# A change to a kernel

A Trainium2 kernel in raw Bass. Each change is traced through the code before it is run; then its result is given, and at the end why.

## The inputs

From the reference program:

~~~python
kernel_name = 'mk_gnn_resnorm_d4_gnn_r32_60a571'
~~~

The reference program's inputs, by name, type and shape:

~~~text
x: float32 [3125, 256]
src: int32 [53125]
dst: int32 [53125]
edge_weight: float32 [53125]
L0_gnn_W: float32 [256, 256]
L0_gnn_b: float32 [256]
L1_gnn_W_rel: float32 [256, 256]
L1_gnn_b_rel: float32 [256]
L1_gnn_W_root: float32 [256, 256]
L2_gnn_W: float32 [4, 256, 64]
L2_gnn_att: float32 [4, 128]
L3_gnn_W: float32 [256, 256]
L3_gnn_b: float32 [256]
~~~

## The kernel

This version passes the check below. Parts that the changes do not touch are left out, as marked.

~~~python
from collections import namedtuple
from contextlib import ExitStack
import numpy as np
import concourse.bass as bass
from concourse import mybir
ALU = mybir.AluOpType
ACT = mybir.ActivationFunctionType
AX_X = mybir.AxisListType.X
F32 = mybir.dt.float32
BF16 = mybir.dt.bfloat16
I32 = mybir.dt.int32
I16 = mybir.dt.int16
P = 128
# ... lines 14 to 17 left out
DEPTH = 4
BIG = 1e30
# ... lines 20 to 22 left out
PAN = 4
NPAN = P // PAN
HALF = NPAN // 2
QUAD = 4
PAIR = 2
QUADS = NPAN // QUAD
HQ = QUADS // 2
HP = HALF // PAIR
# ... lines 31 to 42 left out
def gnn_program(nc, x, src, dst, edge_weight, w0, b0, w_rel, b_rel, w_root, w_att, att, w3, b3, out):
    N, D = x.shape
    E = src.shape[0]
    H, _, F = w_att.shape
# ... lines 47 to 50 left out
    NT = -(-N // P)
# ... lines 52 to 57 left out
    MOST = -(-ROWS // (P // GRAN)) + 1
    assert FULL * EP * KC + REST * KC == E and 0 < REST < EP
    assert GROUPS > 2 * SLOTS and SLOTS % 2 and NPAD - N >= WIN and D == 2 * P
    assert 0 < TAIL <= COLS - GRAN and DEAD * GRAN + P <= P * COLS + GRAN and N < NOWHERE and NT * PAN <= 128 and DLO * DHI >= N and DB * HALF == COLS
    FH = F + 1
    PARTS = 3
    ZG = H * FH + H + H * PARTS // 2
    ES, ED = H * FH, H * FH + H
# ... lines 66 to 76 left out
    before = [sum(b.cnt for b in blocks[0:q]) for q in range(len(blocks) + 1)]
# ... lines 78 to 84 left out
        after, q = {}, first
# ... lines 86 to 123 left out
    ctx = ExitStack()
    with ctx:
        def sb(name, shape, dt=F32):
            return ctx.enter_context(nc.sbuf_tensor(name, shape, dt))
        def sem(name):
            return ctx.enter_context(nc.semaphore(name))
# ... lines 130 to 162 left out
        dinv = sb("dinv", [P, NT])
# ... lines 164 to 189 left out
        xnT = sb("xnT", [P, 2, 2, P])
# ... lines 191 to 199 left out
            def carve(parts, *dims, dt=F32):
                n = int(np.prod(dims))
                words = n if dt in (F32, I32) else -(-n // 2)
                v = whole[0:parts, at[0]:at[0] + words]
                at[0] += words
                if dt != F32:
                    v = v.bitcast(dt)[:, 0:n]
                if len(dims) > 1:
                    names = "abcdef"[:len(dims)]
                    v = v.rearrange(f"p ({' '.join(names)}) -> p {' '.join(names)}", **dict(zip(names, dims)))
                return v
            return carve
        carve = carver(big1)
        y0p = carve(P, NT, 3, D, dt=BF16)
        ac = carve(P, NT, P, dt=BF16)
        carve = carver(big1)
# ... lines 216 to 237 left out
        carve = carver(big1)
        rows1 = carve(P, 2 * TEN, D)
        hot1 = carve(P, 2, TEN, P)
        src_l1 = [carve(P, TEN, dt=I32) for _ in range(LISTS)]
        dst_l1 = [carve(P, TEN, dt=I32) for _ in range(LISTS)]
        w_l1 = [carve(P, TEN) for _ in range(LISTS)]
        rel1 = [carve(P, TEN) for _ in range(2)]
# ... lines 245 to 252 left out
        carve = carver(ring)
# ... lines 254 to 258 left out
        carve = carver(ring)
        stg = carve(P, SLOTS, H, P)
        carve = carver(ring)
        rows0 = carve(P, TEN, 3 * D, dt=BF16)
        iota2 = carve(P, P, PAIR, dt=BF16)
        digs = [carve(P, 5, HALF, dt=BF16) for _ in range(2)]
        raw = carve(NPAN, P, FIELDS, dt=BF16)
        off = carve(NPAN, P, dt=BF16)
        keep = carve(P, MOST)
        hot0 = carve(P, 2 * TEN // PAIR, P, PAIR, dt=BF16)
        src_l0 = [carve(P, TEN, dt=I32) for _ in range(LISTS)]
        dst_l0s = carve(P, LISTS * TEN, dt=I32)
        dst_l0 = [dst_l0s[:, j * TEN:(j + 1) * TEN] for j in range(LISTS)]
        first_node = carve(P, LAYER)
        rel0 = carve(P, TEN, dt=BF16)
        cur1 = carve(NPAN, 1, dt=I32)
        cur2 = carve(NPAN, 1, dt=I32)
        panel1 = carve(NPAN, 1)
        carve = carver(ring)
        carve(P, 2 * NPAD)
        zts = [carve(P, ZG)]
        carve = carver(work)
        oh = [(carve(P, HP, P, PAIR, dt=BF16), carve(P, HP, NT * PAN, PAIR, dt=BF16),
               carve(P, 3, HP, NT * PAN, PAIR, dt=BF16)) for _ in range(2)]
        carve = carver(work)
        ys = carve(P, DEPTH, D)
        within = carve(EP, GROUPS, KC)
        carve = carver(work)
        val = carve(EP, 3, HW, KC)
        prob = carve(EP, 2, KC, HW)
        pen = carve(EP, 3, WIN, KC)
        hot16 = carve(EP, SLOTS, KC, WIN, dt=BF16)
        idx = carve(EP, GROUPS, KC, dt=I32)
        hotT = carve(2 * WIN, PAIRS, EP, dt=BF16)
        vmax = carve(EP, HW)
        edw = carve(2 * WIN, SLOTS, 2, H * PARTS // 2)
        raw_lg = carve(EP, KC, H)
        zero_lg = carve(EP, KC, H)
        mg = carve(2 * WIN, 2)
        dm = carve(P, HW)
        resc = carve(P, 3, HW)
        zts.append(carve(P, ZG))
        banks = [ctx.enter_context(nc.psum_tensor(f"bank{i}", [P, 512], F32)) for i in range(8)]
        cnt_banks, w_banks, out_banks = banks[0:2], banks[2:4], banks[4:6]
        digT = banks[6][:, 0:P].bitcast(BF16)[:, 0:5 * NPAN].rearrange("p (f c) -> p f c", f=5)
        xnT_bank = banks[6][:, 2 * P:4 * P]
        rr_bank = banks[7]
        hotT_bank = banks[2][0:2 * WIN, :].bitcast(BF16)[:, 0:PAIRS * P].rearrange("p (c e) -> p c e", c=PAIRS)
        sum_banks = (banks[0], banks[1], banks[7])
        ed_bank, vmaxT_bank, mb_bank = banks[4], banks[5], banks[6]
        mnew = banks[3][:, 0:HW]
        ed_lg, leaky_lg, lg = (banks[3][0:EP, HW + j * KC * H:HW + (j + 1) * KC * H].rearrange("p (c h) -> p c h", c=KC)
                               for j in range(3))
        window = banks[3][0:EP, 320:320 + WIN]
        dense_bank, sparse_bank = out_banks
        sparse1_banks, sparse3_banks = banks[2:4], banks[0:2]
        granules = banks[7][0:1, 3 * NPAN:3 * NPAN + NT]
        s_pad = sem("s_pad")
        s_elist, s_starts = sem("s_elist"), sem("s_starts")
        rows_stored = [sem(f"rows_stored{v}") for v in range(3)]
        lists_loaded = [sem(f"lists_loaded{j}") for j in range(LISTS)]
        rows_landed = [sem(f"rows_landed{s}") for s in range(2 * TEN)]
        rel_ready, hot_made, chunk_done, pool_col = sem("rel_ready"), sem("hot_made"), sem("chunk_done"), sem("pool_col")
        ld_dst, ld_src, ld_ew, ld_dsti, ld_x, ld_wts = (sem(f"ld_{n}") for n in ("dst", "src", "ew", "dsti", "x", "wts"))
        s_const, s_dve = sem("s_const"), sem("s_dve")
        s_digits, s_dup = sem("s_digits"), sem("s_dup")
        s_gq, s_hist, s_histc, s_hT, s_colsum, s_colsumc, s_first, s_cur, s_nswb = (
            sem(f"s_{n}") for n in ("gq", "hist", "histc", "hT", "colsum", "colsumc", "first", "cur", "nswb"))
        s_srcs = sem("s_srcs")
        s_tab, s_flat, s_etab = sem("s_tab"), sem("s_flat"), sem("s_etab")
        s_gm, s_gmT, s_dg, s_bb, s_sweeps = (sem(f"s_{n}") for n in ("gm", "gmT", "dg", "bb", "sweeps"))
        s_onehots, s_cnt, s_deg, s_sqd, s_dinv = (sem(f"s_{n}") for n in ("onehots", "cnt", "deg", "sqd", "dinv"))
        s_wT, s_wTc, s_wz = sem("s_wT"), sem("s_wTc"), sem("s_wz")
        b_xT, b_xTc, b_h, b_y, b_p1, b_r1, b_p2, b_p3 = (
            sem(f"b_{n}") for n in ("xT", "xTc", "h", "y", "p1", "r1", "p2", "p3"))
        held = sem("held")
        c_gath, c_raw, c_next, c_off, c_T, c_dig, c_k, c_oh, c_quad, c_cnt, c_cev, c_wad, c_zero, c_dense = (
            sem(f"c_{n}") for n in ("gath", "raw", "next", "off", "T", "dig", "k", "oh", "quad", "cnt", "cev", "wad", "zero",
                                    "dense"))
        tiles = {n: sem(f"tile_{n}") for n in ("u", "mv", "std", "xn", "T", "xnT")}
        e0 = dict(tiles, base=0, **{n: sem(f"e0_{n}") for n in ("rr", "y", "res")})
        e1 = dict(tiles, base=NT, **{n: sem(f"e1_{n}") for n in ("dense", "z", "ed", "zc", "split", "res")})
        e2 = dict(tiles, base=2 * NT, **{n: sem(f"e2_{n}") for n in ("stg", "y", "z", "y3")})
        e3 = dict(tiles, base=3 * NT, **{n: sem(f"e3_{n}") for n in ("dense",)})
        a_loaded = [sem(f"a_loaded{s}") for s in range(4)]
        a_stored = [sem(f"a_stored{j}") for j in range(2)]
        z_stored = [sem(f"z_stored{j}") for j in range(2)]
        out_stored = [sem(f"out_stored{j}") for j in range(2)]
        z_ones = sem("z_ones")
        acc_clear, cleared, edw_clear, half_read = sem("acc_clear"), sem("cleared"), sem("edw_clear"), sem("half_read")
        y = {n: sem(f"L2_{n}") for n in (
            "slot_free", "hot_ready", "added", "based", "moved", "relok", "pen_ready", "hotT_ps", "hotT_ready", "ed_ps", "lg",
            "val_ready", "vmax_ready", "vmaxT", "mg_ready", "mb", "mnew_ready", "dm_ready", "rm_ready",
            "shifted", "resc_ready", "prob_ready", "accmul")}
        gathered = rows_landed[2 * TEN - SLOTS:]
        idx_ready = sem("L2_idx_ready")
        edw_loaded = [sem(f"L2_edw_loaded{s}") for s in range(SLOTS)]
# ... lines 356 to 359 left out
        for step in range(NT + 3):
            for j, begin in enumerate((5, 8, 12)):
                while step >= begin and taken3[j] <= step - 5 and len(blocks3[step]) < PAIR:
# ... lines 363 to 368 left out
        def tile_cols(t):
            return bass.ds(t * P, P)
# ... lines 371 to 388 left out
        block = ctx.enter_context(nc.Block())
        @block.sync
        def _(sp):
            sp.wait_ge(s_pad, 1)
            def edges(a, d, extra, loaded):
                whole = bass.AP(d.tensor, d.offset, [[COLS, P - 1], [1, COLS + extra]])
# ... lines 395 to 423 left out
            sp.dma_start(etab[:, :], bass.AP(flat.tensor, 0, [[GRAN * FIELDS, ROWS + 1], [1, P * FIELDS]])).then_inc(s_etab, 16)
# ... lines 425 to 428 left out
            for b in range(0, NT, 5):
                sp.wait_ge(b_p3, b + 5)
                sp.dma_start(y0tab[b * P:(b + 5) * P, :].rearrange("(t p) f -> p t f", p=P),
                             y0p[:, b:b + 5].rearrange("p t j f -> p t (j f)")).then_inc(rows_stored[0], 16)
# ... lines 433 to 437 left out
            def lists(q):
                b, j = blocks[q], q % LISTS
                start = sp.value_load(starts[0:1, b.tile:b.tile + 1], min_val=0, max_val=CAP)
                with sp.Fori(0, nswb) as r:
# ... lines 442 to 445 left out
                    def load(to, table):
                        part = table[bass.ds(edge, P * b.wide)].rearrange("(p j) -> p j", j=b.wide)[:, b.at:b.at + b.cnt]
                        sp.dma_start(to[j][:, 0:b.cnt], part).then_inc(lists_loaded[j], 16)
# ... lines 449 to 512 left out
            with sp.Fori(0, nsw) as r:
                sp.wait_ge(y["based"], r + 1)
                sp.sem_inc(held, 1)
                for g in range(GROUPS):
# ... lines 517 to 519 left out
                    for j in range(2):
                        sp.dma_start(edw[j * WIN:(j + 1) * WIN, s, j, :], ztab[bass.ds(base, WIN), ED:ZG]).then_inc(edw_loaded[s], 16)
# ... lines 522 to 532 left out
            def store_out(t):
# ... lines 534 to 536 left out
                sp.dma_start(out[t * P:t * P + n, :], xnT[0:n, m % 2].rearrange("p k n -> p (k n)")).then_inc(
# ... lines 538 to 553 left out
        def _(pool):
            G = nc.gpsimd
            G.iota(ident[:], [[1, P]], base=0, channel_multiplier=-1, allow_small_or_imprecise_dtypes=True)
            G.iota(iota2, [[1, P], [0, PAIR]], base=0, channel_multiplier=0,
# ... lines 558 to 571 left out
            def edge_rows(col, i):
# ... lines 573 to 575 left out
                G.tensor_copy(cur1, cur[:, bass.ds(col, 1)]).then_inc(pool_col, 1)
                G.tensor_copy(panel1, panel[:, bass.ds(col, 1)]).then_inc(pool_col, 1)
                pool.wait_ge(pool_col, 3 * i + 2)
                pool.sem_inc(held, 1)
                G.indirect_dma_start(out=raw.rearrange("p e f -> p (e f)"), out_offset=None, in_=etab[:, :],
                                     in_offset=bass.IndirectOffsetOnAxis(ap=cur1[:, 0:1], axis=0)).then_inc(c_gath, 16)
# ... lines 582 to 584 left out
                G.tensor_copy(cur[:, bass.ds(col, 1)], cur2).then_inc(c_next, 1)
                pool.wait_ge(c_gath, i * 16 + 16)
                pool.sem_inc(held, 1)
                G.tensor_scalar(off, raw[:, :, PID].bitcast(I16), panel1[:, 0:1], 256.0, ALU.is_equal,
                                ALU.mult).then_inc(c_off, 1)
                pool.wait_ge(c_off, i + 1)
                G.tensor_tensor(raw[:, :, CODE], raw[:, :, CODE], off, ALU.add).then_inc(c_raw, 1)
            def gathers(q):
                b, j = blocks[q], q % LISTS
                with pool.Fori(0, nswb) as r:
# ... lines 595 to 598 left out
                    for c in range(b.cnt):
                        s = slot_of(q, c)
                        if q < LAYER:
                            pool.wait_ge(chunk_done, slot0_free(nswb, q, c, r))
                            pool.sem_inc(held, 1)
                            G.indirect_dma_start(
                                out=rows0[:, s, :], out_offset=None, in_=y0tab[:, :],
                                in_offset=bass.IndirectOffsetOnAxis(ap=src_l0[j][:, c:c + 1], axis=0)).then_inc(rows_landed[s], 16)
                        else:
                            G.indirect_dma_start(
                                out=rows1[:, s, :], out_offset=None, in_=(y1tab if q < 2 * LAYER else y3tab)[:, :],
                                in_offset=bass.IndirectOffsetOnAxis(ap=src_l1[j][:, c:c + 1], axis=0)).then_inc(rows_landed[s], 16)
# ... lines 611 to 645 left out
            with pool.Fori(0, nsw) as r:
                for g in range(GROUPS):
                    s = g % SLOTS
                    pool.wait_ge(y["slot_free"], r * GROUPS + (g + 1))
                    pool.sem_inc(held, 1)
                    for c in range(KC):
                        G.indirect_dma_start(
                            out=rows[0:EP, s, c, 0:ZG], out_offset=None, in_=ztab[:, :],
                            in_offset=bass.IndirectOffsetOnAxis(ap=idx[:, g, c:c + 1], axis=0),
                        ).then_inc(gathered[s], 16)
            pool.wait_ge(rows_stored[2], 16 * NT)
            pool.wait_ge(e2["stg"], NT)
            for q in range(2 * LAYER, 3 * LAYER):
                gathers(q)
        @block.scalar
        def _(act):
            S = nc.scalar
            act.wait_ge(s_digits, 1)
            S.copy(dlo, dlo_i)
            S.copy(dhi, dhi_i).then_inc(s_dup, 1)
            act.wait_ge(s_deg, 1)
            S.activation(dinv[:], deg[:], ACT.Sqrt).then_inc(s_sqd, 1)
            def scaled(t):
                act.wait_ge(b_h, t + 1)
                act.wait_ge(s_dinv, 1)
                if t >= DEPTH:
                    act.wait_ge(b_p3, t - DEPTH + 1)
                h = out_banks[t % 2][:, 0:D]
                S.activation(ys[:, t % DEPTH, :], h, ACT.Copy, scale=dinv[:, t:t + 1]).then_inc(b_y, 1)
                S.activation(y0p[:, t, 0, :], h, ACT.Copy, scale=dinv[:, t:t + 1]).then_inc(b_p1, 1)
            act.wait_ge(s_flat, 32)
            act.wait_ge(s_elist, 96)
            for t in range(NT + 1):
                if t < NT:
                    scaled(t)
                if t >= 1:
                    act.wait_ge(b_r1, t)
                    S.copy(y0p[:, t - 1, 1, :], ys[:, (t - 1) % DEPTH, :]).then_inc(b_p2, 1)
            act.wait_ge(s_nswb, 1)
            nswb = act.value_load(nswb_i[0:1, 0:1], min_val=1, max_val=MOST)
            def digits(i, h, first=False):
                act.wait_ge(c_T, i + 2)
                if not first:
                    act.wait_ge(c_oh, i * 2 + (h - 1))
                S.copy(digs[h], digT[:, :, h * HALF:(h + 1) * HALF]).then_inc(c_dig, 1)
            def counts(i, q):
                act.wait_ge(c_cnt, i * QUADS + (q + 1))
                S.copy(ac[:, :, q * QUAD * PAN:(q + 1) * QUAD * PAN],
                       cnt_banks[q % 2][:, 0:NT * QUAD * PAN].rearrange("p (b d) -> p b d", b=NT)).then_inc(c_cev, 1)
            def deviation(e, t):
                act.wait_ge(e["mv"], e["base"] + t + 1)
                S.activation(std[:, t % 2], mv[:, t % 2, 1:2], ACT.Sqrt, bias=epsc[:, :]).then_inc(e["std"], 1)
            def transposed(e, t, freed):
                act.wait_ge(e["T"], e["base"] + t + 1)
                if t >= 2:
                    act.wait_ge(freed, t - 1)
                S.copy(xnT[:, t % 2], xnT_bank.rearrange("p (k n) -> p k n", k=2)).then_inc(e["xnT"], 1)
            for h in range(2):
                digits(0, h, first=True)
            def rows_of_layer1(m):
                act.wait_ge(e0["rr"], m + 1)
                S.copy(ybuf[:, order0[m], :], rr_bank[:, D:2 * D]).then_inc(e0["y"], 1)
            for k in range(ND + 3):
                if k < ND:
                    with act.Fori(0, nswb) as r:
                        i = nswb * k + r
                        for q in range(QUADS // 2):
                            counts(i, q)
                        for h in range(2):
# ... lines 715 to 728 left out
            def attention_rows(k):
# ... lines 730 to 735 left out
                S.copy(edf[:, k % 2], zp[:, ED:ED + H]).then_inc(e1["ed"], 1)
                S.copy(zts[k % 2][:, ES:ED], zp[:, ES:ED])
                S.copy(zts[k % 2][:, 0:H * FH].rearrange("p (h f) -> p h f", h=H)[:, :, 0:F],
                       zp[:, 0:H * FH].rearrange("p (h f) -> p h f", h=H)[:, :, 0:F]).then_inc(e1["zc"], 1)
            def cleared_max(part):
                words = part.shape[1]
                S.activation(part, far[:].to_broadcast([P, words]), ACT.Copy, scale=1.0 / 3).then_inc(cleared, 1)
# ... lines 743 to 776 left out
            with act.Fori(0, nsw) as r:
                def copy_hots(k):
# ... lines 779 to 781 left out
                    S.copy(hotT[:], hotT_bank[:, :, 0:EP]).then_inc(y["hotT_ready"], 1)
                def penalties(k):
# ... lines 784 to 786 left out
                    S.activation(pen[:, k % 3].rearrange("p w c -> p c w"), hot16[:, k % SLOTS], ACT.Identity, bias=far[0:EP, :],
                                 scale=3 * BIG).then_inc(y["pen_ready"], 1)
                def exponentials(k):
# ... lines 790 to 792 left out
                    S.activation(resc[:, k % 3, :], dm[:, :], ACT.Exp).then_inc(y["resc_ready"], 1)
                    act.wait_ge(y["shifted"], i + 1)
                    act.wait_ge(y["slot_free"], i + (SLOTS - 1))
                    S.activation(prob[:, k % 2, :, :], val[:, k % 3].rearrange("p a c -> p c a"), ACT.Exp).then_inc(y["prob_ready"], 1)
# ... lines 797 to 802 left out
            def stage(t):
                if t >= SLOTS:
                    act.wait_ge(e2["y"], t - SLOTS + 1)
                S.copy(stg[0:FH, t % SLOTS], acc_h[0:FH, :, tile_cols(t)]).then_inc(e2["stg"], 1)
# ... lines 807 to 809 left out
            for t in range(NT + 3):
# ... lines 811 to 814 left out
                if t >= 3:
                    act.wait_ge(e2["z"], t - 2)
                    S.copy(ybuf[:, t - 3, :], rr_bank[:, 0:D]).then_inc(e2["y3"], 1)
# ... lines 818 to 822 left out
        def _(dve):
# ... lines 824 to 839 left out
            V.memset(keep[:, 1:], 1.0)
            V.memset(keep[:, 0:1], 0.0)
# ... lines 842 to 868 left out
            link(V.tensor_scalar(d_i, d, PAN - 1, None, ALU.bitwise_and))
# ... lines 870 to 877 left out
            for j in range(3):
                V.tensor_copy(tab[:, :, W1 + j], rest).then_inc(s_tab, 1)
                if j < 2:
                    dve.wait_ge(s_tab, 4 + j)
                    link(V.tensor_tensor(w_r[:, j], rest, tab[:, :, W1 + j], ALU.subtract))
                    rest = w_r[:, j]
            dve.wait_ge(s_dup, 1)
            def numbers(width):
                return iota2[:, 0:width].unsqueeze(1).to_broadcast([P, HP, width, PAIR])
            def repeated(digit, width):
                return digit.rearrange("p (q c) -> p q c", q=HP).unsqueeze(2).to_broadcast([P, HP, width, PAIR])
            def digit_one_hots(b):
# ... lines 890 to 892 left out
                sl = slice(b * HALF, (b + 1) * HALF)
                V.tensor_tensor(oh[j][0][:, :, 0:DLO], numbers(DLO), repeated(dlo[:, sl], DLO), ALU.is_equal)
                V.tensor_tensor(oh[j][1][:, :, 0:DHI], numbers(DHI), repeated(dhi[:, sl], DHI),
# ... lines 896 to 900 left out
            V.tensor_scalar(unsorted[:], banks[5][:, NT:NT + 1], 0.0, float(ROWS), ALU.is_gt, ALU.mult)
# ... lines 902 to 908 left out
            V.tensor_scalar(long[:, 0:len(SPARSE)], granules[:, SPARSE[0]:NT - 1:3], 1.000001 / 3, None, ALU.mult)
            link(V.tensor_scalar(long[:, len(SPARSE):], granules[:, NT - 1:NT], 0.75, None, ALU.mult))
# ... lines 911 to 914 left out
            link(V.tensor_scalar(rounds, rounds, float(P // GRAN), None, ALU.mult))
# ... lines 916 to 926 left out
            link(V.tensor_scalar(first_f[:], banks[7][0:NPAN, 4 * NPAN:4 * NPAN + NT], sorted_[0:NPAN, :], None, ALU.mult))
            V.tensor_scalar(starts[:], first_f[0:1, :], float(GRAN), None, ALU.mult).then_inc(s_starts, 1)
            V.tensor_scalar(cur[:], first_f[:], float(DEAD), None, ALU.min).then_inc(s_cur, 1)
            def xT_copy(t):
                dve.wait_ge(b_xT, t + 1)
                if t >= 2:
                    dve.wait_ge(b_h, t - 1)
                V.tensor_copy(xnT[:, t % 2].rearrange("p k n -> p (k n)"), banks[1 + 5 * (t % 2)][:, 0:D]).then_inc(b_xTc, 1)
            for b in range(DB // 2 + 6, DB - 2):
                digit_one_hots(b)
            xT_copy(0)
            digit_one_hots(DB - 2)
            xT_copy(1)
# ... lines 940 to 945 left out
            for b in range(2):
                ins = V.tensor_scalar(deg[b * DLO:(b + 1) * DLO, :], cnt[:, b, :], 1.0, None, ALU.add)
            ins.then_inc(s_deg, 1)
            dve.wait_ge(s_sqd, 1)
            V.reciprocal(dinv[:], dinv[:]).then_inc(s_dinv, 1)
            def attention_weights(k, j):
                if j == 0:
                    V.tensor_copy(wz[:, k, 0:H * FH].rearrange("p (h f) -> p h f", h=H)[:, :, 0:F],
                                  watt_r[:, k, :].rearrange("p (h f) -> p h f", h=H))
                at_ = (ES, ED)[j]
                tmp = u2[:, j, :].rearrange("p (h f) -> p h f", h=H)
                link(V.tensor_tensor(tmp, watt_r[:, k, :].rearrange("p (h f) -> p h f", h=H),
                                     att_b[:, :, j * F:(j + 1) * F], ALU.mult))
                link(V.tensor_reduce(wz[:, k, at_:at_ + H], tmp, AX_X, ALU.add))
            def relation_weights(m):
                dve.wait_ge(s_wT, m + 1)
                V.tensor_copy(w_rr[:, :, (1 - m) * D:(2 - m) * D],
                              banks[2 + m][:, :].rearrange("p (k o) -> p k o", k=2)).then_inc(s_wTc, 1)
            dve.wait_ge(ld_wts, 160)
            for t in range(NT + 2):
                if 1 <= t < NT - 1:
                    xT_copy(t + 1)
                if t >= 2:
                    v = ys[:, (t - 2) % DEPTH, :]
                    dve.wait_ge(b_p2, t - 1)
                    V.tensor_tensor(y0p[:, t - 2, 2, :], v, y0p[:, t - 2, 1, :], ALU.subtract).then_inc(b_p3, 1)
                if t < NT:
                    v = ys[:, t % DEPTH, :]
                    dve.wait_ge(b_y, t + 1)
                    dve.wait_ge(b_p1, t + 1)
                    V.tensor_tensor(v, v, y0p[:, t, 0, :], ALU.subtract).then_inc(b_r1, 1)
                if t in (6, 9):
                    relation_weights(t // 9)
                elif t in (12, 15, 18, 21):
                    attention_weights((t - 12) // 6, (t - 12) // 3 % 2)
            V.tensor_copy(unsorted[:], epsc[:]).then_inc(s_wz, 1)
            dve.wait_ge(s_nswb, 1)
            nswb = dve.value_load(nswb_i[0:1, 0:1], min_val=1, max_val=MOST)
            def one_hot_lo(h):
                V.tensor_tensor(oh[h][0], numbers(P), repeated(digs[h][:, LO], P), ALU.is_equal)
            def one_hot_code(h):
                V.tensor_tensor(oh[h][1], numbers(NT * PAN), repeated(digs[h][:, CODE], NT * PAN), ALU.is_equal).then_inc(c_k, 1)
            def weighted(i, h, j):
                if j == 0:
                    dve.wait_ge(c_k, i * 2 + (h + 1))
                ins = V.tensor_tensor(oh[h][2][:, j], oh[h][1], repeated(digs[h][:, W1 + j], NT * PAN), ALU.mult)
                if j == 2:
                    ins.then_inc(c_oh, 1)
            def free_half(i, h, first=False):
                dve.wait_ge(c_dig, i * 2 + (h + 1))
                if not first:
                    dve.wait_ge(c_quad, i * QUADS + (QUADS // 2 * (h + 1) - QUADS))
            def add_weights(t, i, q, r):
                dve.wait_ge(c_quad, i * QUADS + (q + 1))
                dve.wait_ge(c_wad, i * QUADS + (q + 1))
                part = aw[t % 2][:, :, q * QUAD * PAN:(q + 1) * QUAD * PAN]
                V.scalar_tensor_tensor(out=part, in0=part, scalar=keep[:, bass.ds(r, 1)],
                                       in1=w_banks[q % 2][:, 0:NT * QUAD * PAN].rearrange("p (b d) -> p b d", b=NT),
                                       op0=ALU.mult, op1=ALU.add).then_inc(c_wad, 1)
            def variance(e, t):
                link(V.bn_stats(stats[:, t % 2, :], u2[:, t % 2, :]))
                V.bn_aggr(mv[:, t % 2, :], stats[:, t % 2, :]).then_inc(e["mv"], 1)
            def normalise(e, t, to):
                dve.wait_ge(e["std"], e["base"] + t + 1)
                link(V.reciprocal(rstd[:, t % 2], std[:, t % 2]))
                V.tensor_scalar(to, u2[:, t % 2, :], mv[:, t % 2, 0:1], rstd[:, t % 2], ALU.subtract,
                                ALU.mult).then_inc(e["xn"], 1)
            def sums0(m, k):
                t, u = order0[m], u2[:, m % 2, :]
                if t in dense_of:
                    dve.wait_ge(c_dense, nswb * (k + 1))
                    bank = dense_bank
                else:
                    dve.wait_ge(chunk_done, sparse_done(nswb, 0, t))
                    bank = sparse_bank
                V.scalar_tensor_tensor(out=u, in0=bank[:, 0:D], scalar=dinv[:, t:t + 1], in1=bias[:, 0, :],
                                       op0=ALU.mult, op1=ALU.add).then_inc(e0["u"], 1)
                dve.wait_ge(e0["u"], m + 1)
# ... lines 1024 to 1029 left out
            def hot_rows(to):
                V.tensor_tensor(to, iota2.unsqueeze(1).to_broadcast([P, TEN // PAIR, P, PAIR]),
                                rel0.rearrange("p (q c) -> p q c", q=TEN // PAIR).unsqueeze(2).to_broadcast(
                                    [P, TEN // PAIR, P, PAIR]), ALU.is_equal).then_inc(hot_made, 1)
            def first_hots0():
                dve.wait_ge(lists_loaded[0], list_loads(0) + 1)
                V.tensor_scalar(rel0, dst_l0[0], first_node[:, 0:1], None, ALU.subtract).then_inc(rel_ready, 1)
                dve.wait_ge(rel_ready, 1)
                hot_rows(hot0[:, 0:TEN // PAIR])
            def next_hots0(q):
                j, following = q % LISTS, (q + 1) % LISTS
                with dve.Fori(0, nswb) as r:
# ... lines 1042 to 1051 left out
                    V.tensor_scalar(rel0, dst_l0s[:, bass.ds(at, TEN)], first_node[:, bass.ds(node, 1)], None,
                                    ALU.subtract).then_inc(rel_ready, 1)
                    dve.wait_ge(rel_ready, nswb * q + r + 2)
                    hot_rows(hot0[:, bass.ds(half * (TEN // PAIR), TEN // PAIR)])
            def hots1(q):
                b, j = blocks[q], q % 2
                dst_l, w_l = dst_l1[q % LISTS], w_l1[q % LISTS]
                with dve.Fori(0, nswb) as r:
                    dve.wait_ge(lists_loaded[q % LISTS], lists_here(nswb, q, r))
                    V.tensor_scalar(rel1[j][:, 0:b.cnt], dst_l[:, 0:b.cnt], float(b.tile * P), None,
                                    ALU.subtract).then_inc(rel_ready, 1)
                    dve.wait_ge(rel_ready, nswb * q + r + 2)
                    dve.wait_ge(chunk_done, two_blocks_back(nswb, q, r))
                    for c in range(b.cnt):
                        ins = V.tensor_scalar(hot1[:, j, c, :], iota_w[:], rel1[j][:, c:c + 1], w_l[:, c:c + 1],
                                              ALU.is_equal, ALU.mult)
# ... lines 1068 to 1114 left out
            link(V.scalar_tensor_tensor(out=within, in0=dstf[:], scalar=BIG / 2, in1=dstf[:], op0=ALU.is_lt, op1=ALU.mult))
            link(V.tensor_scalar(gmin[:], gmin[:], float(N), None, ALU.min))
            V.tensor_reduce(gmax[:], within, AX_X, ALU.max).then_inc(s_gm, 1)
            def group_ranges():
# ... lines 1119 to 1121 left out
                link(V.tensor_tensor(cspan[:], cmax[:], cmin[:], ALU.subtract))
                V.tensor_scalar(dgmin[:, 0, :], ident[0:GROUPS, 0:GROUPS], cmin[:, 0:1], None, ALU.mult)
                V.tensor_scalar(dgmin[:, 1, :], ident[0:GROUPS, 0:GROUPS], cspan[:, 0:1], None, ALU.mult).then_inc(s_dg, 1)
# ... lines 1125 to 1133 left out
            def split(t):
                part = zts[t % 2][:, ED:ZG].bitcast(BF16).rearrange("p (j h) -> p j h", j=PARTS)
                dve.wait_ge(e1["ed"], t + 1)
                for j in range(PARTS):
                    left = edf[:, t % 2] if j == 0 else edr[:, j - 1]
                    V.tensor_copy(part[:, j, :], left).then_inc(e1["split"], 1)
                    if j < PARTS - 1:
                        dve.wait_ge(e1["split"], 5 * t + 2 * j + 1)
                        V.tensor_tensor(edr[:, j], left, part[:, j, :], ALU.subtract).then_inc(e1["split"], 1)
# ... lines 1143 to 1145 left out
            def sums1(m):
                t = order1[m]
                if t in dense_of:
                    dve.wait_ge(e1["dense"], dense_of[t] + 1)
                    bank = out_banks[dense_of[t] % 2]
                else:
                    dve.wait_ge(chunk_done, sparse_done(nswb, 1, t))
                    bank = sparse1_banks[sparse_order[1].index(t) % 2]
                dve.wait_ge(e1["res"], m + 1)
                V.tensor_tensor(u2[:, m % 2, :], bank[:, 0:D], x_sb[:, t, :], ALU.add).then_inc(e1["u"], 1)
# ... lines 1156 to 1180 left out
            def attention(r):
# ... lines 1182 to 1201 left out
                def logits_leaky(k):
                    dve.wait_ge(y["lg"], 5 * number(k) + 7)
                    V.scalar_tensor_tensor(out=leaky_lg, in0=raw_lg, scalar=SLOPE, in1=raw_lg, op0=ALU.mult,
                                           op1=ALU.max).then_inc(y["lg"], 1)
                def logits_zero(k):
                    dve.wait_ge(y["lg"], 5 * number(k) + 8)
                    V.tensor_scalar(zero_lg, leaky_lg, 0.0, NEG, ALU.is_equal, ALU.mult).then_inc(y["lg"], 1)
# ... lines 1209 to 1231 left out
                def new_max(k):
                    rwin = runmax[:, :, bass.ds(window_base(k), WIN)]
# ... lines 1234 to 1237 left out
                def max_change(k):
                    dve.wait_ge(y["mnew_ready"], number(k) + 2)
                    dve.wait_ge(y["resc_ready"], number(k) + 1)
                    V.tensor_tensor(dm[:].rearrange("p (h w) -> p h w", h=H), runmax[:, :, bass.ds(window_base(k), WIN)], new,
                                    ALU.subtract).then_inc(y["dm_ready"], 1)
                def shifted(k):
                    V.tensor_tensor(val[:, k % 3], val[:, k % 3], mnew[0:EP].unsqueeze(2).to_broadcast([EP, HW, KC]),
                                    ALU.subtract).then_inc(y["shifted"], 1)
                def keep_max(k):
                    dve.wait_ge(y["dm_ready"], number(k) + 1)
                    V.tensor_scalar(runmax[:, :, bass.ds(window_base(k), WIN)], new, -BIG, None,
                                    ALU.max).then_inc(y["rm_ready"], 1)
                def rescale(k):
                    i = number(k)
                    awin = acc_h[0:FH, :, bass.ds(window_base(k), WIN)]
                    dve.wait_ge(y["resc_ready"], i + 2)
                    dve.wait_ge(y["added"], i + SLOTS)
                    V.tensor_tensor(awin, awin, resc[0:FH, k % 3].rearrange("p (h w) -> p h w", h=H), ALU.mult).then_inc(
                        y["accmul"], 1)
                def add_sums(k):
                    i = number(k)
                    awin = acc_h[0:FH, :, bass.ds(window_base(k), WIN)]
# ... lines 1260 to 1263 left out
                for g in range(-2, GROUPS + 2):
                    for part, k in ((masked, 0), (new_max, -1), (partition_max, 0), (max_change, -1), (one_hots, 2),
# ... lines 1266 to 1268 left out
                        if has(g + k):
                            part(g + k)
# ... lines 1271 to 1274 left out
            V.tensor_tensor(dstf[:], dstf[:], base_f[0:EP, :].unsqueeze(2).to_broadcast([EP, GROUPS, KC]),
                            ALU.subtract).then_inc(y["relok"], 1)
            with dve.Fori(0, nsw) as r:
# ... lines 1278 to 1282 left out
                V.tensor_scalar(dstf[:], dstf[:], float(WIN), None, ALU.subtract).then_inc(y["relok"], 1)
                V.tensor_scalar(base_f[:], base_f[:], float(WIN), None, ALU.add).then_inc(y["moved"], 1)
                dve.wait_ge(y["moved"], r + 1)
            def attended(t):
# ... lines 1287 to 1291 left out
                V.tensor_tensor(u.rearrange("p (h f) -> p h f", h=H), yp[:, :, 0:F],
                                den[:, 1, :].unsqueeze(2).to_broadcast([P, H, F]), ALU.mult).then_inc(e2["u"], 1)
# ... lines 1294 to 1301 left out
            def sums3(m):
                t, u = order3[m], u2[:, m % 2, :]
                if t in dense_of:
                    dve.wait_ge(e3["dense"], dense_of[t] + 1)
                    bank = banks3[dense_of[t] % 3]
                else:
                    dve.wait_ge(chunk_done, sparse_done(nswb, 2, t))
                    bank = sparse3_banks[sparse_order[2].index(t) % 2]
                V.tensor_tensor(u, bank[:, 0:D], bias[:, 2, :], ALU.add).then_inc(e3["u"], 1)
# ... lines 1311 to 1317 left out
                normalise(e3, m, xnT[:, m % 2].rearrange("p k n -> p (k n)"))
# ... lines 1319 to 1329 left out
        def _(pe):
            mm = nc.tensor.matmul
            T = nc.tensor.transpose
            def count(b):
                j = b % 2
                pe.wait_ge(s_onehots, b + 1)
                for c in range(HALF):
                    ins = mm(banks[0][0:DLO, 0:DHI], oh[j][0][:, c // PAIR, 0:DLO, c % PAIR],
                             oh[j][1][:, c // PAIR, 0:DHI, c % PAIR],
                             start=(b == 0 and c == 0), stop=(b == DB - 1 and c == HALF - 1), skip_group_check=True)
                ins.then_inc(s_cnt, 1)
            pe.wait_ge(s_gq, 1)
            mm(banks[5][:, NT:NT + 1], ones[:], disorder[:], start=True, stop=True, skip_group_check=True)
            for c in range(CGRP):
                ins = mm(banks[5][0:NPAN, 0:NT], gq_lo[:, c, :], gq_hi[:, c, :], start=(c == 0), stop=(c == CGRP - 1),
                         skip_group_check=True)
            ins.then_inc(s_hist, 1)
            for b in range(DB // 2):
                count(b)
            pe.wait_ge(s_histc, 1)
            mm(banks[7][0:NT, 0:NPAN], hist[:], ones[0:NPAN, 0:NPAN], start=True, stop=True)
            mm(granules, ones[0:NPAN, 0:1], hist[:], start=True, stop=True)
            T(banks[7][0:1, 2 * NPAN:3 * NPAN], hmax[:], ident[0:NPAN, 0:NPAN]).then_inc(s_colsum, 1)
            for b in range(DB // 2, DB // 2 + 3):
                count(b)
            pe.wait_ge(s_colsumc, 1)
            mm(banks[7][0:NPAN, 4 * NPAN:4 * NPAN + NT], upper[:], hist[:], start=True, stop=False)
            mm(banks[7][0:NPAN, 4 * NPAN:4 * NPAN + NT], colsum[:], upper[0:NT, 0:NT], start=False, stop=True).then_inc(
                s_first, 1)
            def turn_x(t):
                if t >= 2:
                    pe.wait_ge(b_xTc, t - 1)
                for k in range(2):
                    ins = T(banks[1 + 5 * (t % 2)][:, k * P:(k + 1) * P], x_sb[:, t, k * P:(k + 1) * P], ident[:, :])
                ins.then_inc(b_xT, 1)
            def weigh_x(t):
                pe.wait_ge(b_xTc, t + 1)
                if t >= 2:
                    pe.wait_ge(b_p1, t - 1)
                for k in range(2):
                    ins = mm(out_banks[t % 2][:, 0:D], xnT[:, t % 2, k, :], w0_sb[:, k, :], start=(k == 0), stop=(k == 1))
                ins.then_inc(b_h, 1)
            for b in range(DB // 2 + 3, DB - 3):
                count(b)
            pe.wait_ge(ld_x, 32)
            for t in range(2):
                turn_x(t)
            pe.wait_ge(ld_wts, 160)
            count(DB - 3)
            weigh_x(0)
            count(DB - 2)
            weigh_x(1)
            count(DB - 1)
            for m, w in enumerate((wrel_r, wroot_r)):
                for ki in range(2):
                    for ko in range(2):
                        ins = T(banks[2 + m][:, ki * D + ko * P:ki * D + (ko + 1) * P], w[:, ko, ki * P:(ki + 1) * P], ident[:, :])
                ins.then_inc(s_wT, 1)
            for t in range(2, NT):
                turn_x(t)
                if t >= 3:
                    weigh_x(t - 1)
            weigh_x(NT - 1)
            pe.wait_ge(s_nswb, 1)
            nswb = pe.value_load(nswb_i[0:1, 0:1], min_val=1, max_val=MOST)
            def turn_fields(i, k):
                pe.wait_ge(c_raw, i + 1)
                if k >= 2:
                    pe.wait_ge(e0["xnT"], summed0(k - 2)[-1] + 1)
                if k >= 0:
                    pe.wait_ge(c_dig, i * 2)
                pe.sem_inc(held, 1)
                for f in range(5):
                    ins = T(digT[:, f, :], raw[:, :, f], ident16[0:NPAN, 0:NPAN])
                ins.then_inc(c_T, 1)
            def adjacency(i, q):
                h, b = q // (QUADS // 2), q % 2
                if q % (QUADS // 2) == 0:
                    pe.wait_ge(c_oh, i * 2 + (h + 1))
                pe.wait_ge(c_cev, i * QUADS + (q + 1))
                pe.wait_ge(c_wad, i * QUADS + (q + QUADS - 1))
                lo, code, wtd = oh[h]
                for k in range(QUAD):
                    cols = slice(k * PAN, (k + 1) * PAN)
                    g, m = divmod(q % HQ * QUAD + k, PAIR)
                    ins = mm(cnt_banks[b][:, 0:NT * QUAD * PAN].rearrange("p (b d) -> p b d", b=NT)[:, :, cols],
                             lo[:, g, :, m], code[:, g, :, m].rearrange("p (b d) -> p b d", b=NT), start=True, stop=True, skip_group_check=True)
                ins.then_inc(c_cnt, 1)
                for k in range(QUAD):
                    cols = slice(k * PAN, (k + 1) * PAN)
                    g, m = divmod(q % HQ * QUAD + k, PAIR)
                    for j in range(3):
                        ins = mm(w_banks[b][:, 0:NT * QUAD * PAN].rearrange("p (b d) -> p b d", b=NT)[:, :, cols],
                                 lo[:, g, :, m], wtd[:, j, g, :, m].rearrange("p (b d) -> p b d", b=NT), start=(j == 0), stop=(j == 2), skip_group_check=True)
                ins.then_inc(c_quad, 1)
            def aggregate(i):
                pe.wait_ge(c_cev, i * QUADS + (QUADS + 2))
                for b in range(NT):
                    for j in range(3):
                        ins = mm(dense_bank[:, 0:D], ac[:, b, :], y0p[:, b, j, :], start=False, stop=False,
                                 skip_group_check=True)
                ins.then_inc(c_dense, 1)
            def turn_x_next(e, m, t):
                pe.wait_ge(e["xn"], e["base"] + m + 1)
                if m >= 1:
                    pe.wait_ge(e["xnT"], e["base"] + m)
                for k in range(2):
                    ins = T(xnT_bank[:, k * P:(k + 1) * P], x_sb[:, t, k * P:(k + 1) * P], ident[:, :])
                ins.then_inc(e["T"], 1)
            def relate(m):
                pe.wait_ge(e0["xnT"], m + 1)
                if m >= 1:
                    pe.wait_ge(e0["y"], m)
                    pe.wait_ge(e0["res"], m)
                for k in range(2):
                    ins = mm(rr_bank[:, 0:2 * D], xnT[:, m % 2, k, :], w_rr[:, k, :], start=(k == 0), stop=(k == 1))
                ins.then_inc(e0["rr"], 1)
            def first_dense(items):
                for m in items:
                    t = order0[m]
                    pe.wait_ge(e0["y"], m + 1)
                    ins = mm(out_banks[0][:, 0:D], slots1[0][:, t, :], ybuf[:, t, :], start=(m == 0), stop=(m == NT - 1),
                             skip_group_check=True)
                return ins
            def init0(bank, t):
                for j in range(3):
                    mm(bank[:, 0:D], ident16[:, :], y0p[:, t, j, :], start=(j == 0), stop=False, skip_group_check=True)
            def scatter0(q):
# ... lines 1458 to 1463 left out
                with pe.Fori(0, nswb) as r:
                    pe.wait_ge(hot_made, nswb * q + r + 1)
                    for c in range(b.cnt):
                        pe.wait_ge(rows_landed[slot_of(q, c)], nswb * (16 * slot_uses[q][c]) + r * 16 + 16)
                        for j in range(3):
                            ins = mm(sparse_bank[:, 0:D], hot0[:, q % 2 * (TEN // PAIR) + c // PAIR, :, c % PAIR], rows0[:, c, j * D:(j + 1) * D],
                                     start=False, stop=False, skip_group_check=True)
                        ins.then_inc(chunk_done, 1)
            def scatter1(q, e, v, place, pair, nsw=None):
                b, order = blocks[q], sparse_order[v]
                j = order.index(b.tile)
                bank = pair[j % 2]
                if opens(q):
                    if j >= 2:
                        pe.wait_ge(e["u"], e["base"] + place[order[j - 2]] + 1)
                    mm(bank[:, 0:D].rearrange("p (a b) -> p a b", b=32), ident16[:, :],
                       zero16[:].unsqueeze(1).to_broadcast([P, D // 32, 32]), start=True, stop=False, skip_group_check=True)
                with pe.Fori(0, nswb) as r:
                    pe.wait_ge(hot_made, nswb * q + r + 2)
                    for c in range(b.cnt):
# ... lines 1484 to 1488 left out
                        mm(bank[:, 0:D], hot1[:, q % 2, c, :], rows1[:, s, :], start=False, stop=False,
                           skip_group_check=True).then_inc(chunk_done, 1)
            pe.wait_ge(b_p3, NT)
            pe.wait_ge(s_wTc, 2)
            pe.sem_inc(c_cev, 2)
# ... lines 1494 to 1530 left out
            def dense(k, bank, slots, yready, e, place, buffers, taken=0):
# ... lines 1532 to 1535 left out
                for b in range(taken, NT):
                    if k == 0:
                        pe.wait_ge(yready, b + 1)
                    ins = mm(bank[:, 0:D], slots[s][:, b, :], ybuf[:, b, :], start=(b == 0), stop=(b == NT - 1),
                             skip_group_check=True)
                ins.then_inc(e["dense"], 1)
            def attention_inputs(t):
                pe.wait_ge(e1["xnT"], NT + t + 1)
                if t >= 1:
                    pe.wait_ge(e1["zc"], t)
                for k in range(2):
                    ins = mm(rr_bank[:, 0:ED + H], xnT[:, t % 2, k, :], wz[:, k, :], start=(k == 0), stop=(k == 1))
                ins.then_inc(e1["z"], 1)
            pe.wait_ge(s_wz, 1)
            def last_dense():
# ... lines 1551 to 1554 left out
                for b in range(NT):
# ... lines 1556 to 1564 left out
                    ins = mm(out_banks[k % 2][:, 0:D], slots1[k % 4][:, b, :], ybuf[:, b, :], start=(b == 0),
                             stop=(b == NT - 1), skip_group_check=True)
# ... lines 1567 to 1569 left out
            for k in range(ND + 2):
# ... lines 1571 to 1583 left out
                if 1 <= k < ND:
                    dense(k, out_banks[k % 2], slots1, e0["y"], e1, place1, 2)
# ... lines 1586 to 1589 left out
                elif k == 4:
                    pe.wait_ge(s_dg, 1)
                    mm(banks[1][:, 0:2 * GROUPS], ones[0:GROUPS, :], dgmin[:].rearrange("p a g -> p (a g)"),
# ... lines 1593 to 1602 left out
            def attention_products(r):
# ... lines 1604 to 1613 left out
                def destination_logits(k):
# ... lines 1615 to 1618 left out
                    for q, c in enumerate(first_of_pair):
                        j = 2 * q - c
                        ins = mm(ed_bank[0:EP, (c + j) * PARTS * H:(c + 2) * PARTS * H], hotT[:, q, :],
# ... lines 1622 to 1631 left out
                def spread_max(k):
# ... lines 1633 to 1635 left out
                    for j in range(2):
                        ins = mm(mb_bank[:, j * 2 * WIN:(j + 1) * 2 * WIN], mg[:, j:j + 1].to_broadcast([2 * WIN, P]),
                                 ident[0:2 * WIN, 0:2 * WIN], start=True, stop=True, skip_group_check=True)
                    ins.then_inc(y["mb"], 1)
                columns = ident16[:, :].unsqueeze(1).to_broadcast([P, 4, P])
                def stream(bank, times):
                    for _ in range(times):
                        mm(bank[0:32, :].rearrange("p (a b) -> p a b", a=4), ident16[:, 0:32], columns, start=True, stop=True,
                           skip_group_check=True)
# ... lines 1645 to 1650 left out
                def sums(k, heads):
# ... lines 1652 to 1654 left out
                    for h in heads:
                        for c in range(KC):
                            ins = mm(sum_banks[k % 3][0:FH, h * WIN:(h + 1) * WIN], rows[0:EP, s, c, h * FH:(h + 1) * FH],
# ... lines 1658 to 1680 left out
            pe.wait_ge(e1["xnT"], NT + NT)
# ... lines 1682 to 1699 left out
            for t in range(NT + 3):
                if t + 1 < NT:
                    turn_sums(t + 1)
                for j, b in blocks3[t]:
# ... lines 1704 to 1706 left out
                    mm(banks3[j][:, 0:D], slots3[j][:, b, :], ybuf[:, b, :], start=(b == 0), stop=False, skip_group_check=True)
                if 2 <= t <= NT + 1:
                    turn_x_next(e2, t - 2, t - 2)
                if t >= 3:
                    k = t - 3
                    pe.wait_ge(e2["xnT"], 2 * NT + k + 1)
                    if k >= 1:
                        pe.wait_ge(e2["y3"], k)
                    for j in range(2):
                        ins = mm(rr_bank[:, 0:D], xnT[:, k % 2, j, :], w3_sb[:, j, :], start=(j == 0), stop=(j == 1))
# ... lines 1717 to 1736 left out
~~~

## The check

Each version is built for the chip and then run in the instruction-level simulator with its race detector on. The run must end, and the outputs must be finite and agree with the reference within bounds. A version can fail by a data race, a semaphore race, a deadlock, NaN or inf, wrong values, a read of memory that it has not written, or a refusal by the build. The simulator fills memory that was never written with NaN and refuses most reads of bytes that still belong to an earlier tile.

## Change 1, to the kernel above

~~~diff
--- before.py
+++ after.py
@@ -278,8 +278,9 @@
         carve(P, 2 * NPAD)
         zts = [carve(P, ZG)]
         carve = carver(work)
-        oh = [(carve(P, HP, P, PAIR, dt=BF16), carve(P, HP, NT * PAN, PAIR, dt=BF16),
-               carve(P, 3, HP, NT * PAN, PAIR, dt=BF16)) for _ in range(2)]
+        oh_lo = [carve(P, HP, P, PAIR, dt=BF16) for _ in range(2)]
+        oh_code = [carve(P, 4, HP, NT * PAN, PAIR, dt=BF16) for _ in range(2)]
+        oh = [(oh_lo[h], oh_code[h][:, 0], oh_code[h][:, 1:4]) for h in range(2)]
         carve = carver(work)
         ys = carve(P, DEPTH, D)
         within = carve(EP, GROUPS, KC)
@@ -298,8 +299,11 @@
         dm = carve(P, HW)
         resc = carve(P, 3, HW)
         zts.append(carve(P, ZG))
-        banks = [ctx.enter_context(nc.psum_tensor(f"bank{i}", [P, 512], F32)) for i in range(8)]
-        cnt_banks, w_banks, out_banks = banks[0:2], banks[2:4], banks[4:6]
+        pairs = [ctx.enter_context(nc.psum_tensor(f"pair{i}", [P, 1024], F32)) for i in range(2)]
+        banks = [pairs[i // 2][:, i % 2 * 512:(i % 2 + 1) * 512] for i in range(4)]
+        banks += [ctx.enter_context(nc.psum_tensor(f"bank{i}", [P, 512], F32)) for i in range(4, 8)]
+        out_banks = banks[4:6]
+        quads = [pair[:, :].rearrange("p (e j w) -> p j w e", e=QUAD * PAN, j=2)[:, :, 0:NT, :] for pair in pairs]
         digT = banks[6][:, 0:P].bitcast(BF16)[:, 0:5 * NPAN].rearrange("p (f c) -> p f c", f=5)
         xnT_bank = banks[6][:, 2 * P:4 * P]
         rr_bank = banks[7]
@@ -690,8 +694,7 @@
                 S.copy(digs[h], digT[:, :, h * HALF:(h + 1) * HALF]).then_inc(c_dig, 1)
             def counts(i, q):
                 act.wait_ge(c_cnt, i * QUADS + (q + 1))
-                S.copy(ac[:, :, q * QUAD * PAN:(q + 1) * QUAD * PAN],
-                       cnt_banks[q % 2][:, 0:NT * QUAD * PAN].rearrange("p (b d) -> p b d", b=NT)).then_inc(c_cev, 1)
+                S.copy(ac[:, :, q * QUAD * PAN:(q + 1) * QUAD * PAN], quads[q % 2][:, 0]).then_inc(c_cev, 1)
             def deviation(e, t):
                 act.wait_ge(e["mv"], e["base"] + t + 1)
                 S.activation(std[:, t % 2], mv[:, t % 2, 1:2], ACT.Sqrt, bias=epsc[:, :]).then_inc(e["std"], 1)
@@ -999,8 +1002,7 @@
                 dve.wait_ge(c_quad, i * QUADS + (q + 1))
                 dve.wait_ge(c_wad, i * QUADS + (q + 1))
                 part = aw[t % 2][:, :, q * QUAD * PAN:(q + 1) * QUAD * PAN]
-                V.scalar_tensor_tensor(out=part, in0=part, scalar=keep[:, bass.ds(r, 1)],
-                                       in1=w_banks[q % 2][:, 0:NT * QUAD * PAN].rearrange("p (b d) -> p b d", b=NT),
+                V.scalar_tensor_tensor(out=part, in0=part, scalar=keep[:, bass.ds(r, 1)], in1=quads[q % 2][:, 1],
                                        op0=ALU.mult, op1=ALU.add).then_inc(c_wad, 1)
             def variance(e, t):
                 link(V.bn_stats(stats[:, t % 2, :], u2[:, t % 2, :]))
@@ -1408,19 +1410,18 @@
                     pe.wait_ge(c_oh, i * 2 + (h + 1))
                 pe.wait_ge(c_cev, i * QUADS + (q + 1))
                 pe.wait_ge(c_wad, i * QUADS + (q + QUADS - 1))
-                lo, code, wtd = oh[h]
                 for k in range(QUAD):
-                    cols = slice(k * PAN, (k + 1) * PAN)
                     g, m = divmod(q % HQ * QUAD + k, PAIR)
-                    ins = mm(cnt_banks[b][:, 0:NT * QUAD * PAN].rearrange("p (b d) -> p b d", b=NT)[:, :, cols],
-                             lo[:, g, :, m], code[:, g, :, m].rearrange("p (b d) -> p b d", b=NT), start=True, stop=True, skip_group_check=True)
+                    ins = mm(quads[b][:, :, :, k * PAN:(k + 1) * PAN], oh_lo[h][:, g, :, m],
+                             oh_code[h][:, 0:2, g, :, m].rearrange("p j (b d) -> p j b d", b=NT),
+                             start=(k % PAIR == 0), stop=False, skip_group_check=True)
                 ins.then_inc(c_cnt, 1)
                 for k in range(QUAD):
-                    cols = slice(k * PAN, (k + 1) * PAN)
                     g, m = divmod(q % HQ * QUAD + k, PAIR)
-                    for j in range(3):
-                        ins = mm(w_banks[b][:, 0:NT * QUAD * PAN].rearrange("p (b d) -> p b d", b=NT)[:, :, cols],
-                                 lo[:, g, :, m], wtd[:, j, g, :, m].rearrange("p (b d) -> p b d", b=NT), start=(j == 0), stop=(j == 2), skip_group_check=True)
+                    for j in range(2, 4):
+                        ins = mm(quads[b][:, 1, :, k * PAN:(k + 1) * PAN], oh_lo[h][:, g, :, m],
+                                 oh_code[h][:, j, g, :, m].rearrange("p (b d) -> p b d", b=NT),
+                                 start=False, stop=(j == 3), skip_group_check=True)
                 ins.then_inc(c_quad, 1)
             def aggregate(i):
                 pe.wait_ge(c_cev, i * QUADS + (QUADS + 2))
~~~

### Trace

1. The hunks, in order.
   - Hunk 1, `work` carving: two `oh` tuples become `oh_lo` (2 buffers) and `oh_code` (2 buffers with 4 planes). `oh[h]` is rebuilt as views.
   - Hunk 2, PSUM: banks 0-3 become two tensors `pair0`, `pair1` of [P, 1024]. `banks[0:4]` become slices of them, `cnt_banks` and `w_banks` go, and `quads` comes in.
   - Hunk 3, `counts` (ScalarE): the source becomes `quads[q % 2][:, 0]`; it increments `c_cev`.
   - Hunk 4, `add_weights` (VectorE): `in1` becomes `quads[q % 2][:, 1]`; it increments `c_wad`.
   - Hunk 5, `adjacency` (TensorE): count and first weight part go in one matmul, parts 2 and 3 accumulate. `c_cnt` and `c_quad` stay where they were.

2. Hunk 1, do the operands keep shape and bytes? The constants are NPAN = 32, HALF = 16, HP = 8, QUADS = 8, HQ = 4. Before, each h held P + NT\*PAN + 3\*NT\*PAN columns per (HP, PAIR). Now two `oh_lo` plus two four-plane `oh_code` hold the same total, so there is no growth. `oh[h][1]` is plane 0 and `oh[h][2]` is planes 1 to 3, so `oh[h][2][:, j]` in `weighted` writes plane 1 + j. `digit_one_hots` writes `oh[j][1][:, :, 0:DHI]`, which is still a legal slice. Every plane that the new matmul reads has its writer: plane 0 in `one_hot_code`, planes 1 to 3 in `weighted`. `c_oh` rises only at j == 2, and `adjacency` waits `c_oh` at `q % (QUADS // 2) == 0` before its first matmul. The DVE writes of planes 0, 1 and 2 precede that increment on a FIFO engine. This closes.

3. Hunk 2, where does `quads` lie? 1024 = 16 \* 2 \* 32, so w has 32 values, and element (j, w, e) sits at e\*64 + j\*32 + w. The assertion `NT * PAN <= 128` gives NT <= 32, so `0:NT` fits. e = 0..7 fills columns 0..511, the first bank; e = 8..15 fills 512..1023, the second. Both j = 0 and j = 1 are therefore present in both banks of a pair. q even uses `pair0` (banks 0 and 1), q odd uses `pair1` (banks 2 and 3).

4. Does one matmul stay in one bank? k = 0 covers e 0..3, columns up to 255; k = 1 covers e 4..7, columns 256..511; k = 2 and 3 do the same in the second bank. The output has 2\*NT\*4 <= 256 elements. Shapes are [P, 2, NT, 4] on both sides, three free dims. Legal.

5. Are the accumulation bits right? `start=(k % PAIR == 0)` is true at k = 0 and k = 2, the first write into each bank. The Trainium skill's PSUM page says such a start clears the bits of the whole 2 KiB bank, and that a later write without it overwrites where the bit is clear. k = 0 clears bank A and writes e 0..3; k = 1 finds clear bits at e 4..7 and overwrites. Then j = 2 and j = 3 add onto `quads[b][:, 1]`, which already holds plane 1. The result is code in j = 0 and W1 + W2 + W3 in j = 1, as before. The start at k = 2 touches only the second bank. Values are right.

6. Is a pair free before it is rewritten? With n = i\*8 + q, `adjacency` waits `c_cev` >= n + 1. `pe.sem_inc(c_cev, 2)` supplies 2, so counts 0..n-2 have been taken. It also waits `c_wad` >= n + 7. The initial value of `c_wad` is in left-out lines; with 8, adds 0..n-2 are done, and this matches the `add_weights` wait of n + 1, which then means that add n - 8 is done. For n = 0, 1, 9 and the last, the pair's previous user is n - 2, so reuse is covered on both readers.

7. Are reads ordered against writes inside one quad? Take i = 0, q = 0. TensorE issues four matmuls into banks 0 and 1, and the fourth carries `ins.then_inc(c_cnt, 1)`. With no further wait it issues eight more matmuls into `quads[0][:, 1, :, ...]`, which are columns of banks 0 and 1 too, and the last of these carries `c_quad`. ScalarE waits `act.wait_ge(c_cnt, i * QUADS + (q + 1))`, value 1, and copies `quads[0][:, 0]`, reading all 128 partitions of banks 0 and 1.

8. Does anything hold the eight later matmuls behind that copy, or the copy behind them? The only PE waits in `adjacency` stand before the first loop, and `c_cev` there asks only for n - 2. The copy's only printed wait is `c_cnt`. Nothing orders the two, so ScalarE reads banks 0 and 1 while TensorE writes banks 0 and 1, in all four quadrants. Before the change the same overlap was harmless: counts stood in banks 0 and 1, weights in banks 2 and 3.

9. Do the disjoint columns save it? The bytes differ: j = 0 against j = 1. The PSUM page says that two engines on one bank and quadrant at once collide even at disjoint columns, and that the kernel must guard by bank and quadrant. The printed kernel respects this elsewhere: `turn_fields`, writing `digT` in bank 6, waits `e0["xnT"]`, although `xnT_bank` is other columns of that bank. The suspicion stands.

10. Is the overlap only possible, or met in time? After `c_cnt` the eight matmuls stream NT\*4 columns each, several hundred nanoseconds in all. A ScalarE copy of 16\*NT elements that is ready starts inside that window. At q = 5 in a middle trip nothing differs: value i\*8 + 6, `pair1`, banks 2 and 3. The last quad behaves alike. It recurs at every quad.

11. Hunk 4: VectorE waits `c_quad` >= n + 1, after all twelve matmuls, so its own read is clear of quad n's writes. It does not wait `c_cev`, however, so ScalarE's copy of j = 0 may still be reading the same two banks while VectorE reads j = 1. The same page counts reads against reads as a collision, so this is a second unordered pair. Its operand shape [P, NT, 16] matches `part`, and only one input is in PSUM.

12. Other uses of `banks[0:4]`, such as `count`, `relation_weights`, `hotT_bank`, `mnew` and `sparse1_banks`, now slice an AP of the pair. Columns and banks are unchanged, and `.rearrange` and `.bitcast` are applied to slices as in `digT`. Any use of the removed names in left-out lines is not visible.

13. Weighing. Layout, bits, values and buffer reuse close. What does not close is the ScalarE copy of `quads[b][:, 0]` against the TensorE writes to `quads[b][:, 1]` after `c_cnt`: same banks, no order, from the first quad on. The ScalarE and VectorE reads of one pair come second. A PSUM bank conflict is the forecast; a pass would need the check to look only at bytes.

Verdict before the run: it fails with a data race (chance of passing: 10 in 100).

### Result

The version failed with a data race.

~~~text
PsumBankConflict: PSUM bank conflict (core 0): Activation READ(pair0) and the earlier PE WRITE(pair0) both use PSUM bank 0, partitions 0-31, and nothing orders them: the earlier instruction is PE instruction #572 and engine Activation is only synchronized with PE instructions through #568.
Prior Instruction I-27080 :  PE Matmult out=[dt.float32@pair0_set+288:[[1024, 128], [1, 25], [64, 4]]] in=[dt.bfloat16@work_set+8897:[[16896, 128], [2, 100]], dt.bfloat16@work_set+1:[[16896, 128], [2, 128]]] start_tensor_calc=False stop_tensor_calc=True tile_size=(128, 128) tile_position=(0, 0) 
Current Instruction I-11197 : ACT TensorCopy wait:S[c_cnt]>=R[Activation_tmp_11194] out=[dt.bfloat16@big1_set+19200:[[25600, 128], [128, 25], [1, 16]]] in=[dt.float32@pair0_set:[[1024, 128], [1, 25], [64, 16]]]  update:S[c_cev]++1
~~~

## Trying a fix

Steps 7 and 8 found it: the ACT wait on `c_cnt` covers PE through #568, while #572, writing pair0+288 (j = 1, k = 1, last part), lies behind it. Step 11's second pair, ScalarE against VectorE reads, needs an order too.

~~~diff
--- before.py
+++ after.py
@@ -694,5 +694,5 @@
                 S.copy(digs[h], digT[:, :, h * HALF:(h + 1) * HALF]).then_inc(c_dig, 1)
             def counts(i, q):
-                act.wait_ge(c_cnt, i * QUADS + (q + 1))
+                act.wait_ge(c_quad, i * QUADS + (q + 1))
                 S.copy(ac[:, :, q * QUAD * PAN:(q + 1) * QUAD * PAN], quads[q % 2][:, 0]).then_inc(c_cev, 1)
             def deviation(e, t):
@@ -1001,4 +1001,5 @@
             def add_weights(t, i, q, r):
                 dve.wait_ge(c_quad, i * QUADS + (q + 1))
+                dve.wait_ge(c_cev, i * QUADS + (q + 3))
                 dve.wait_ge(c_wad, i * QUADS + (q + 1))
                 part = aw[t % 2][:, :, q * QUAD * PAN:(q + 1) * QUAD * PAN]
~~~

The copy now follows all twelve matmuls, and the add follows the copy: `c_cev` starts at 2, so n + 3 means copy n is done. No PE wait lies between `c_cnt` and `c_quad`. `digits` needs only one-hots that precede the adds, so no cycle shows in printed lines. Left-out loop order, and banks 2 and 3 being reused after the last add, remain the risks; they look modest. Chance of passing: 79 in 100.

The patched version passed the check.

The run confirms, in the simulator and not on a chip, that the two waits together cure the reported conflict with the `quads` layout kept. It does not show that the added `c_cev` wait is needed: neither hunk ran alone. Given up are the overlap of the count copy with the weight matmuls of its own quad, and that of the copy with VectorE's read of that quad. Among printed lines, `c_cnt` now has no waiter, so its increment could go if no left-out line waits for it. The forecast says that `digits` "needs only one-hots that precede the adds"; for adds 0 to 3 of a trip that rests on left-out loop order. The word "only" is wrong as well: `digits` also waits for `c_T`, which `turn_fields` raises behind its waits for `c_raw` and, depending on `k`, for `c_dig` and `e0["xnT"]`.

## Why change 1 failed

The message refuses a read and a write by two engines on one bank and 32-partition quadrant, at different columns, because nothing orders them. The PSUM page's rule asks for an order between any two engines there, reads against reads included. Before the change `c_cnt` was a sound early signal because the matmuls of its quad issued after it wrote `w_banks` (banks 2 and 3), which the copy of `cnt_banks` never touched. A chip could be harmed too, where the two accesses overlap in time: the PSUM page measures `PSUM_COLLISION` at disjoint columns, with wrong data for the reader (not run for this kernel).

The trace in hindsight. The forecast was right, and steps 7, 8 and 9 decided it and hold. Step 6 is false at n = 0 and 1 where it names n - 2 as the pair's previous user: no quad n - 2 exists there, and the printed earlier TensorE writers of those banks are `count`, `turn_x` and the weight transposes that `relation_weights` copies out. Its conclusion for the VectorE reader also rests on an initial `c_wad` of 8, which no printed line shows; the finding does not use it.

The message confirms the layout of step 3: with NT = 25 the offsets and strides printed are those derived. The matmul that it prints is a weight matmul of k = 1, so it does not show the shapes of the joint matmul in step 4. The patched version passed with the layout and the start flags kept, so step 5's accumulation argument agrees with the simulator's values.

Step 11's second pair, VectorE's read against the ScalarE copy, was not reported in the failing run, which stopped at the first pair. The patched version orders it, so no run shows whether the check would have refused it.

To carry over. When a change moves two results that are signalled at different times into the same PSUM banks, check each early increment: the reader it releases may share a bank and quadrant with matmuls still to be issued, or with another engine's read, only where a wait orders the two, whichever columns they use.
